# A change to a kernel

A Trainium2 kernel in raw Bass. Each change is traced through the code before it is run; then its result is given, and at the end why.

## The inputs

From the reference program:

~~~python
kernel_name = 'mk_xattn_ffn_d1_seqx_r4_4d04ca'
~~~

The reference program's inputs, by name, type and shape:

~~~text
x: float32 [8, 512, 256]
ctx_1024: float32 [8, 512, 256]
L0_xattn_wq_w: float32 [256, 256]
L0_xattn_wq_b: float32 [256]
L0_xattn_wk_w: float32 [256, 256]
L0_xattn_wk_b: float32 [256]
L0_xattn_wv_w: float32 [256, 256]
L0_xattn_wv_b: float32 [256]
L0_xattn_wo_w: float32 [256, 256]
L0_xattn_wo_b: float32 [256]
L0_ffn_router_w: float32 [8, 256]
L0_ffn_w1: float32 [8, 256, 1024]
L0_ffn_w2: float32 [8, 1024, 256]
~~~

## The kernel

This version passes the check below. Parts that the changes do not touch are left out, as marked.

~~~python
from contextlib import ExitStack
import concourse.bass as bass
from concourse import mybir
F32 = mybir.dt.float32
F16 = mybir.dt.float16
BF16 = mybir.dt.bfloat16
I32 = mybir.dt.int32
U32 = mybir.dt.uint32
ALU = mybir.AluOpType
ACT = mybir.ActivationFunctionType
AX = mybir.AxisListType
P = 128
B, T, D = 8, 512, 256
NH, DH = 16, 16
KC = D // P
TT = T // P
E, HID = 8, 1024
HC = HID // P
N = B * T
REGION = N + P
XW = D
W_CW, W_ID, ROWW = XW, XW + E, XW + E + 1
WSC = 256.0
PARTS = 3
RUNS = ((0, 48, 0, 3), (48, 32, 0, 2), (80, 16, 0, 1))
# ... lines 26 to 38 stand in the diff
    rows_d = nc.dram_tensor("rows_d", [E * REGION, ROWW], F32).ap()
    with ExitStack() as ctx:
        def sb(name, shape, dt=F32):
            return ctx.enter_context(nc.sbuf_tensor(name, shape, dt))
# ... lines 43 to 47 left out
        ident16 = sb("ident16", [P, P], F16)
        tri = sb("tri", [P, P], BF16)
        ones = sb("ones", [P, P], BF16)
        iota_e = sb("iota_e", [P, TT, E])
        region = sb("region", [P, TT, E])
        tok_id = sb("tok_id", [P, B * TT], I32)
        pad_row = sb("pad_row", [P, ROWW])
        wq = sb("wq", [P, KC, D])
# ... lines 56 to 59 left out
        bqk = sb("bqk", [P, 4])
        bvb = sb("bvb", [P, D])
        bob = sb("bob", [P, D])
        xt = sb("xt", [P, TT, D])
        xr = sb("xr", [P, TT, D])
        ct = sb("ct", [P, KC, T])
        xn = sb("xn", [P, TT, D])
# ... lines 67 to 70 left out
        kst = sb("kst", [P, 4, 4, T], BF16)
        vn = sb("vn", [P, TT, D])
        vaug = sb("vaug", [P, 4, TT, 4, 32])
# ... lines 74 to 77 left out
        x1 = sb("x1", [P, TT, D])
        xn2 = sb("xn2", [P, TT, D])
# ... lines 80 to 90 left out
        eps_t = sb("eps_t", [P, 1])
# ... lines 92 to 96 left out
        base = sb("base", [P, 2, E])
        slots = sb("slots", [P, 2 * TT])
        slots_u = sb("slots_u", [P, 2 * TT], U32)
        cnt_i = sb("cnt_i", [P, 4, E], I32)
        cnt_f = sb("cnt_f", [P, 3, E])
        tab = sb("tab_tiles", [P, 2, E + 1], I32)
        wst = sb("wst", [P, 4 * HID])
        wsh = sb("wsh", [P, 8 * HID], F16)
        whl = [sb(f"whl{q}", [P, 8 * HID], F16) for q in range(2)]
        hf = xt[:].rearrange("p a b -> p (a b)")
# ... lines 107 to 113 stand in the diff
        meta_id = sb("meta_id", [P, 1], U32)
        iota_t = sb("iota_t", [P, TN])
        tt_f = wst[:, 0:2 * TN * (E - 1)].rearrange("p (a t e) -> p a t e", a=2, e=E - 1)
        tt_s = wst[:, 2 * HID:2 * HID + 7 * TN].rearrange("p (a t) -> p a t", a=7)
        tile_tab = sb("tile_tab", [P, 2, TN], I32)
        ys = pvs[:, 0:D]
        A = ps("A", [P, 2, T])
# ... lines 121 to 130 stand in the diff
        qk_in = [sem(f"s_qk{g}") for g in range(4)]
        mrow = [sem(f"s_mrow{g}") for g in range(4)]
        wld = [sem(f"s_wld{q}") for q in range(2)]
        def wait(eng, s, value):
            eng.wait_ge(s, value)
            if not isinstance(value, int):
                eng.sem_inc(S["passed"], 1)
        A4 = M[1][:].rearrange("p (q j r) -> p q j r", q=TT, j=4)
        XT16 = M[1][:].bitcast(F16)[:, 0:4 * P]
# ... lines 140 to 143 left out
        def _(sp):
            def load_w(w, src, sem_):
                sp.dma_start(w[:], src.rearrange("(c p) n -> p c n", p=P)).then_inc(sem_, 16)
            def load_x(b):
                sp.dma_start(xt[:], x[bass.ds(b, 1)].rearrange("a (t p) d -> p (a t) d", p=P)).then_inc(S["x_in"], 16)
            def load_ct(b):
                sp.dma_start(ct[:], ctxT[bass.ds(b, 1)].rearrange("a (c p) t -> p (a c) t", p=P)).then_inc(S["ct_in"], 16)
            def store_parts(n, i):
                dst, h = scr[i // 2], i % 2
                for c in range(PARTS):
                    wait(sp, (S["p1"], S["p2"], S["p3"])[c], 4 * n + ORDER.index(i) + 1)
                    at = c if i < 2 else PARTS - 1 - c
                    sp.dma_start(dst[bass.ds(n, 1), 8 * h:8 * h + 8, at].rearrange("a h d t -> (a h) d t"),
                                 parts[:, i, c, :]).then_inc(st_part[i], 16)
            def load_stack(n, g, first):
# ... lines 159 to 162 left out
                for st, src, runs in ((qst, scr[0], RUNS), (kst, scr[1], KRUNS)):
                    for r0, nr, c0, c1 in runs:
                        sp.dma_start(st[r0:r0 + nr, g],
                                     src[bass.ds(n, 1), 4 * g:4 * g + 4, c0:c1].rearrange("a h c d t -> (c d) (a h) t")
                                     ).then_inc(qk_in[g], 16)
            def store_x1(t):
                wait(sp, S["x1_s"], 2 * t + 2)
                sp.dma_start(out[bass.ds(t * T, T)].rearrange("(t p) d -> p t d", p=P), x1[:]).then_inc(S["x1_st"], 16)
            def load_xr(t, first):
                if not first:
                    wait(sp, S["x1_s"], 2 * t)
                sp.dma_start(xr[:], x[bass.ds(t, 1)].rearrange("a (t p) d -> p (a t) d", p=P)).then_inc(S["xr_in"], 16)
            def prep(e, first):
                if not first:
                    wait(sp, S["w_l"], 2 * e)
                sp.dma_start(wst[:, 0:2 * HID].rearrange("p (c n) -> p c n", c=KC),
                             w1[bass.ds(e, 1)].rearrange("a (c p) n -> p (a c) n", p=P)).then_inc(S["w_in"], 16)
                sp.dma_start(wst[:, 2 * HID:4 * HID].rearrange("p (c n) -> p c n", c=HC),
                             w2[bass.ds(e, 1)].rearrange("a (c p) n -> p (a c) n", p=P)).then_inc(S["w_in"], 16)
            def prep_out(e):
                wait(sp, S["w_l"], 2 * e + 2)
# ... lines 184 to 193 stand in the diff
            load_w(wo, woT, S["cin"])
            load_w(rw, rwT, S["cin"])
            for i in ORDER[:3]:
                store_parts(0, i)
            load_stack(0, 0, True)
            store_parts(0, ORDER[3])
            wait(sp, S["xn_s"], TT)
            load_x(1)
# ... lines 202 to 205 left out
            def batch(b, first, last):
                n, t = b + 1, b - 1
                if not first:
                    load_xr(t, first=(isinstance(b, int) and b == 1))
                    load_stack(b, 3, False)
                prep(b, first)
                if not last:
                    for i in ORDER[:2]:
                        store_parts(n, i)
                    wait(sp, S["xn_s"], TT * (n + 1))
# ... lines 216 to 220 left out
                if not last:
                    store_parts(n, ORDER[2])
                    load_stack(n, 0, False)
                    store_parts(n, ORDER[3])
# ... lines 225 to 227 left out
                    load_ct((b + 2) % B)
# ... lines 229 to 231 left out
            with sp.Fori(2, B - 1) as b:
                batch(b, False, False)
            batch(B - 1, False, True)
            store_x1(B - 1)
            wait(sp, S["tabs"], 1)
# ... lines 237 to 250 stand in the diff
                e = sp.value_load(tile_tab[0:1, 1, bass.ds(i, 1)], min_val=0, max_val=E - 1)
                wait(sp, S["y_s"], 2 * i + 2)
                sp.dma_start(meta_cw[:], rows_d[bass.ds(at, P), bass.ds(e + W_CW, 1)],
# ... lines 254 to 266 stand in the diff
            def once(instr, k):
                instr.then_inc(S["ponce"], 1)
                wait(pool, S["ponce"], k)
            once(nc.gpsimd.memset(ident[:], 0.0), 1)
# ... lines 271 to 295 stand in the diff
                wait(pool, S["r_s"], k)
                if not first:
                    wait(pool, st_part[i], 48 * n)
                nc.gpsimd.tensor_copy(parts[:, i, 1, :], rest[:, i % 2, :]).then_inc(S["p2"], 1)
                wait(pool, S["p2"], k)
                nc.gpsimd.tensor_tensor(parts[:, i, 2, :], rest[:, i % 2, :], parts[:, i, 1, :],
                                        ALU.subtract).then_inc(S["p3"], 1)
            def values(n, g, first):
                wait(pool, S["v_sb"], 2 * n + 2)
                if not first:
                    wait(pool, S["pv"], 16 * (n - 1) + 4 * (g + 1))
                c = slice(4 * DH * g, 4 * DH * g + 4 * DH)
                nc.gpsimd.tensor_tensor(vaug[:, g, :, :, 0:DH], vn[:, :, c].rearrange("p t (h d) -> p t h d", h=4),
                                        bvb[:, c].rearrange("p (a h d) -> p a h d", a=1, h=4)
                                        .to_broadcast([P, TT, 4, DH]), ALU.add).then_inc(S["vaug_s"], 1)
            def expert_low(e, k):
                wait(pool, S["w_h"], 16 * e + 8 * k + 8)
                a, hi, lo = wst[:, 2 * HID * k:2 * HID * k + 2 * HID], 4 * HID * k, 4 * HID * k + 2 * HID
                nc.gpsimd.tensor_tensor(wsh[:, lo:lo + 2 * HID], a, wsh[:, hi:hi + 2 * HID],
                                        ALU.subtract).then_inc(S["w_l"], 1)
            def residual(t):
                wait(pool, S["xr_in"], 16 * (t + 1))
                nc.gpsimd.tensor_tensor(xr[:], xr[:], bob[:].rearrange("p (a d) -> p a d", a=1).to_broadcast([P, TT, D]),
                                        ALU.add).then_inc(S["xb"], 1)
            def rows(t, first):
                wait(pool, S["xn2_s"], TT * (t + 1))
                if not first:
                    wait(pool, S["sct"], 128 * t)
                nc.gpsimd.tensor_copy(row16[:, :, 0:D], xn2[:]).then_inc(S["xh"], 1)
                wait(pool, S["xh"], t + 1)
                nc.gpsimd.tensor_tensor(row16[:, :, D:2 * D], xn2[:], row16[:, :, 0:D], ALU.subtract).then_inc(S["xl"], 1)
                nc.gpsimd.tensor_copy(row[:, :, W_ID].bitcast(I32), tok_id[:, bass.ds(t * TT, TT)]).then_inc(S["idw"], 1)
            def scatter(t):
                wait(pool, S["slot"], t + 1)
                wait(pool, S["cw_s"], t + 1)
                wait(pool, S["xl"], t + 1)
                wait(pool, S["idw"], t + 1)
                for c in range(2):
                    for tt in range(TT):
                        pool.indirect_dma_start(
                            rows_d, bass.IndirectOffsetOnAxis(slots_u[:, c * TT + tt:c * TT + tt + 1], axis=0),
# ... lines 337 to 342 stand in the diff
                n, t = b + 1, b - 1
                if not first:
                    values(b, 3, False)
                    residual(t)
                if not last:
                    for i in ORDER:
                        split(n, i, False)
                if not first:
                    wait(pool, S["wprep"], 16 * b)
                expert_low(b, 0)
                if not first:
                    rows(t, first=(isinstance(b, int) and b == 1))
# ... lines 355 to 373 left out
            wait(pool, S["wprep"], 16 * E)
            wait(pool, S["tabs"], 1)
            wait(pool, S["x1_st"], 16 * B)
            def expert(e, q, first, last=False):
                lo = pool.value_load(tab[0:1, 0, bass.ds(e, 1)], min_val=0, max_val=MAXT - 1)
                hi = pool.value_load(tab[0:1, 0, bass.ds(e + 1, 1)], min_val=1, max_val=MAXT)
                if not first and not last:
                    wait(pool, S["s2"], lo)
                    load_weights(e + 1, 1 - q)
                with pool.Fori(lo, hi) as i:
                    wait(pool, S["y_s"], 2 * i + 4)
# ... lines 385 to 391 left out
            expert(E - 2, 0, False)
            expert(E - 1, 1, False, True)
        @block.scalar
# ... lines 395 to 403 stand in the diff
                nc.scalar.activation(lnv[:, k], mv[:, k, :, 1], ACT.Ln, bias=eps_t[:, 0:1]).then_inc(ls, 1)
                act.wait_ge(ls, n + 1)
                nc.scalar.activation(nt[:, k, 0], lnv[:, k], ACT.Exp, scale=-0.5).then_inc(ys_, 1)
            def xnT_copy(n, c, first):
                act.wait_ge(S["xnT_ps"], 2 * n + c + 1)
                if not first and c == 0:
                    act.wait_ge(S["qk_ps"], 4 * n)
                copy(xnT[:, c], M[1][:]).then_inc(S["xnT_sb"], 1)
            def part1(n, i, first, m=2):
                order = ORDER.index(i)
                act.wait_ge(S["qk_ps"], 4 * n + order + 1)
                if not first:
                    act.wait_ge(st_part[i], 48 * n)
                nc.scalar.activation(parts[:, i, 0, :], M[m][:], ACT.Identity, bias=bqk[:, i:i + 1]).then_inc(S["p1"], 1)
            def v_copy(n, h, first, m=2):
                act.wait_ge(S["v_ps"], 2 * n + h + 1)
                if not first and h == 0:
                    act.wait_ge(S["vaug_s"], 4 * n)
                copy(vn[:, 2 * h:2 * h + 2], rows_of(m)).then_inc(S["v_sb"], 1)
            def pv_copy(G, first=False):
# ... lines 424 to 426 left out
                copy(pvs[:], PV[:]).then_inc(S["pve"], 1)
            def attnT_copy(t, c, first):
# ... lines 429 to 431 left out
                copy(attnT[:, c], M[1][:]).then_inc(S["attnT_sb"], 1)
            def xn2T_copy(t, c, first):
# ... lines 434 to 436 left out
                copy(xn2T[:, c], M[1][:]).then_inc(S["xn2T_sb"], 1)
            def lgT_copy(t, first):
                act.wait_ge(S["lgT_ps"], t + 1)
                if not first:
                    act.wait_ge(S["lg_ps"], t)
                copy(lgT[:], M[2][0:E, :]).then_inc(S["lgT_sb"], 1)
# ... lines 443 to 447 left out
            def max_rows(G, g):
                act.wait_ge(S["neg"], 2 * G + 2)
                for c in range(2):
                    act.dma_start(qst[KS + c:KS + c + 1, g].rearrange("a h t -> a (h t)"),
                                  mneg[:, c, :]).then_inc(mrow[g], 16)
            def expert_high(e, c, first):
                if c == 0:
                    act.wait_ge(S["w_in"], 32 * (e + 1))
                    if not first:
                        act.wait_ge(S["wprep"], 16 * e)
                at = T * c + (2 * HID if c >= 4 else 0)
                a = wst[:, T * c:T * c + T]
                nc.scalar.activation(a, a, ACT.Copy, scale=WSC).then_inc(S["w_h"], 1)
                act.wait_ge(S["w_h"], 16 * e + 2 * c + 1)
                copy(wsh[:, at:at + T], a).then_inc(S["w_h"], 1)
            def batch(b, first, last):
# ... lines 464 to 479 stand in the diff
                    if s == 3 and not first:
                        attnT_copy(t, 1, second)
                    if s % 4 == 2 and not (last and s == 14):
# ... lines 483 to 494 stand in the diff
                    for j in range(4):
                        k = (16 * b + s) * 4 + j
                        act.wait_ge(S["b_done"], k + 1)
# ... lines 498 to 504 left out
                    end(s)
            rstd(0, 0)
            part1(0, 2, True, 2)
# ... lines 508 to 513 stand in the diff
            v_copy(0, 1, True, 0)
            max_rows(0, 0)
            batch(0, True, False)
            batch(1, False, False)
            with act.Fori(2, B - 1) as b:
                batch(b, False, False)
            batch(B - 1, False, True)
            t = B - 1
            pv_copy(4 * B - 1)
            attnT_copy(t, 0, False)
            attnT_copy(t, 1, False)
            rstd(t, 1)
            xn2T_copy(t, 0, False)
            xn2T_copy(t, 1, False)
# ... lines 528 to 542 stand in the diff
            def stats_of(src, n, k, tt, wait):
                if wait is not None:
                    dve.wait_ge(*wait)
                v.bn_stats(stats[:, k, tt], src[:, tt]).then_inc(S[("bn", "bn2")[k]], 1)
            def aggregate(n, k):
                for tt in range(TT):
                    wait(dve, S[("bn", "bn2")[k]], TT * n + tt + 1)
                    v.bn_aggr(mv[:, k, tt], stats[:, k, tt]).then_inc(S[("ag", "ag2")[k]], 1)
            def newton(n, k, step):
                y, a, b_, c_, r = (nt[:, k, m] for m in range(5))
                nw = S[("nw", "nw2")[k]]
                if step == 0:
                    dve.wait_ge(S[("y0", "y02")[k]], n + 1)
                    v.tensor_tensor(a, y, y, ALU.mult).then_inc(nw, 1)
                    return
                dve.wait_ge(nw, 4 * n + step)
                if step == 1:
                    v.scalar_tensor_tensor(b_, mv[:, k, :, 1], EPS, a, ALU.add, ALU.mult).then_inc(nw, 1)
                if step == 2:
# ... lines 562 to 572 stand in the diff
                order = ORDER.index(i)
                dve.wait_ge(S["p1"], 4 * n + order + 1)
                if not (first and order < 2):
                    dve.wait_ge(S["p3"], 4 * n + order - 1)
                v.scalar_tensor_tensor(rest[:, i % 2, :], M[m][:], bqk[:, i:i + 1], parts[:, i, 0, :],
                                       ALU.add, ALU.subtract).then_inc(S["r_s"], 1)
# ... lines 579 to 582 left out
            def negate(G):
                dve.wait_ge(S["maxT"], G + 1)
                v.tensor_scalar(mneg[:, 0, :], M[0][0:16, 0:P], -1.0, None, ALU.mult).then_inc(S["neg"], 1)
                dve.wait_ge(S["neg"], 2 * G + 1)
                v.scalar_tensor_tensor(mneg[:, 1, :], M[0][0:16, 0:P], -1.0, mneg[:, 0, :], ALU.mult,
                                       ALU.subtract).then_inc(S["neg"], 1)
            def attend(G, g, b, first):
                dve.wait_ge(S["pvt"], G + 1)
                v.reciprocal(rec[:], A4[:, :, :, DH]).then_inc(S["rec_s"], 1)
                dve.wait_ge(S["rec_s"], G + 1)
                if not first and g == 0:
                    dve.wait_ge(S["attnT_ps"], 2 * b)
                v.tensor_tensor(attn[:, :, 64 * g:64 * g + 64].rearrange("p q (j d) -> p q j d", j=4),
                                A4[:, :, :, 0:DH], rec[:].rearrange("p q (j a) -> p q j a", a=1)
                                .to_broadcast([P, TT, 4, DH]), ALU.mult).then_inc(S["attn_g"], 1)
            def add_residual(t, h, first):
# ... lines 599 to 602 left out
                v.tensor_tensor(x1[:, 2 * h:2 * h + 2], rows_of(2), xr[:, 2 * h:2 * h + 2], ALU.add).then_inc(S["x1_s"], 1)
# ... lines 604 to 640 left out
            def weigh(t, step, first):
# ... lines 642 to 666 left out
                if step == 11:
                    if not first:
                        dve.wait_ge(S["sct"], 128 * t)
# ... lines 670 to 672 left out
            def place(t, step, first):
# ... lines 674 to 683 left out
                if step == 3:
                    i_ = v.tensor_tensor(rt[:, 12], rt[:, 11], rt[:, 4], ALU.mult)
                if step == 4:
                    i_ = v.tensor_tensor(rt[:, 13], rt[:, 11], rt[:, 9], ALU.mult)
                if step == 5:
                    i_ = v.tensor_reduce(slots[:], rt[:, 12:14].rearrange("p a t e -> p (a t) e"), AX.X, ALU.add)
                if step == 6:
                    if not first:
                        dve.wait_ge(S["sct"], 128 * t)
                    v.tensor_copy(slots_u[:], slots[:]).then_inc(S["slot"], 1)
                    return
                if step == 7:
                    i_ = v.tensor_copy(base[:, 1], base[:, 0])
                i_.then_inc(S["plc"], 1)
            def batch(b, first, last):
                n, t = b + 1, b - 1
                second = isinstance(b, int) and b == 1
                def middle(s):
                    if s % 4 == 2 and not (last and s == 14):
# ... lines 703 to 710 stand in the diff
                    if s in QK_STEPS and not last:
# ... lines 712 to 720 stand in the diff
                            place(t, k, second)
                for s in range(STEPS):
# ... lines 723 to 742 stand in the diff
                            for k in range(*WEIGH_AT.get((s, j), (0, 0))):
                                weigh(t, k, second)
                            for k in range(*PLACE_AT.get((s, j), (0, 0))):
                                place(t, k, second)
# ... lines 747 to 749 left out
            for tt in range(TT):
                stats_of(xt, 0, 0, tt, (S["x_in"], 16))
            aggregate(0, 0)
# ... lines 753 to 762 stand in the diff
                if h == 3:
                    negate(0)
            batch(0, True, False)
            batch(1, False, False)
            with dve.Fori(2, B - 1) as b:
                batch(b, False, False)
            batch(B - 1, False, True)
            t = B - 1
            attend(4 * B - 1, 3, t, False)
            add_residual(t, 0, False)
            add_residual(t, 1, False)
            for j in range(TT):
                stats_of(x1, t, 1, j, (S["x1_s"], 2 * t + 2))
# ... lines 776 to 778 left out
            normalise(xn2, x1, t, 1, (S["xl"], t))
# ... lines 780 to 786 left out
            def link(i_):
                nonlocal kf
                kf += 1
                i_.then_inc(S["fin"], 1)
                dve.wait_ge(S["fin"], kf)
            dve.wait_ge(S["plc"], (PT - 1) * B)
# ... lines 793 to 801 left out
            v.tensor_copy(tab[:, 1, 0:E], cnt_i[:, 0]).then_inc(S["tabs"], 1)
            def over_tiles(a):
                return a.rearrange("p (a e) -> p a e", a=1).to_broadcast([P, TN, E - 1])
            dve.wait_ge(S["w_l"], 2 * E)
# ... lines 806 to 816 left out
            v.tensor_copy(tile_tab[:, 1], tt_s[:, 0]).then_inc(S["tabs"], 1)
            dve.wait_ge(S["qk_ps"], 4 * B)
            v.memset(xT[:], 0.0).then_inc(S["xT_s"], 1)
            v.memset(hh, 0.0).then_inc(S["hh_s"], 2)
            v.memset(hl, 0.0).then_inc(S["hl_s"], 2)
            v.memset(ys, 0.0).then_inc(S["y_s"], 2)
            dve.wait_ge(S["xT_s"], 1)
            dve.wait_ge(S["hh_s"], 2)
            dve.wait_ge(S["hl_s"], 2)
            dve.wait_ge(S["tabs"], 1)
            last = dve.value_load(tab[0:1, 0, E:E + 1], min_val=8, max_val=MAXT)
            def xT_copy(i):
                dve.wait_ge(S["t_ps"], i + 1)
                v.tensor_copy(xT[:], XT16).then_inc(S["xT_s"], 1)
            def h_split(i, wait_s2):
                for k in range(2):
                    c = slice(T * k, T * k + T)
                    dve.wait_ge(S["gelu"], 2 * i + k + 3)
                    if wait_s2:
                        dve.wait_ge(S["s2"], i)
                    v.tensor_copy(hh[:, c], hf[:, c]).then_inc(S["hh_s"], 1)
                    dve.wait_ge(S["hh_s"], 2 * i + k + 3)
                    v.tensor_tensor(hl[:, c], hf[:, c], hh[:, c], ALU.subtract).then_inc(S["hl_s"], 1)
            def y_scale(i):
                dve.wait_ge(S["s2"], i + 1)
                dve.wait_ge(S["meta"], 32 * i + 32)
                dve.wait_ge(S["scat"], 16 * i + 16)
                v.tensor_copy(meta_id[:], meta_in[:]).then_inc(S["y_s"], 1)
                v.tensor_scalar(ys, PV[:, 0:D], meta_cw[:, 0:1], 1.0 / WSC, ALU.mult,
                                ALU.mult).then_inc(S["y_s"], 1)
# ... lines 847 to 851 left out
                y_scale(i - 1)
                h_split(i, True)
            y_scale(last - 1)
# ... lines 855 to 861 stand in the diff
                for tt in range(TT):
                    i_ = tr(M[1][:, P * tt:P * tt + P], xn[:, tt, P * c:P * c + P], ident[:])
                i_.then_inc(S["xnT_ps"], 1)
            def qk_piece(n, i, after, m=2):
                if after is not None:
                    pe.wait_ge(*after)
                if i >= 2:
                    pe.wait_ge(S["ct_in"], 16 * (n + 1))
                else:
                    pe.wait_ge(S["xnT_sb"], 2 * n + 2)
                w, src = ((wq, xnT), (wk, ct))[i // 2]
                h = i % 2
                for c in range(KC):
                    i_ = mm(M[m][:], w[:, c, P * h:P * h + P], src[:, c, :], start=(c == 0), stop=(c == KC - 1))
                i_.then_inc(S["qk_ps"], 1)
            def v_piece(n, h, after, m=2):
                pe.wait_ge(*after)
                for q in range(2):
                    t_ = 2 * h + q
                    for c in range(KC):
                        i_ = mm(rows_of(m)[:, q], ct[:, c, P * t_:P * t_ + P], wv[:, c, :], start=(c == 0), stop=(c == KC - 1))
                i_.then_inc(S["v_ps"], 1)
            def max_piece(G, par, after):
                pe.wait_ge(*after)
                pe.wait_ge(S["red"], 16 * G + 16)
                tr(M[0][0:16, 0:P], mx[:, par].rearrange("p h t -> p (h t)"), ident[:]).then_inc(S["maxT"], 1)
# ... lines 888 to 913 left out
            def lgT_piece(t, after):
                pe.wait_ge(*after)
                pe.wait_ge(S["xn2T_sb"], 2 * t + 2)
                for c in range(KC):
                    i_ = mm(M[2][0:E, :], rw[:, c, :], xn2T[:, c, :], start=(c == 0), stop=(c == KC - 1))
                i_.then_inc(S["lgT_ps"], 1)
# ... lines 920 to 964 left out
            def batch(b, first, last):
                n, t = b + 1, b - 1
                second = isinstance(b, int) and b == 1
                def middle(s):
                    if s % 4 == 2 and not (last and s == 14):
                        G = 4 * b + s // 4 + 1
                        after = (S["neg"], 2 * G)
                        if s == 2 and not (first or second):
# ... lines 973 to 980 left out
                    if s == 4 and not last:
                        xnT_piece(n, 0, (S["xnT_sb"], 2) if first else (S["attnT_sb"], 2 * t + 2))
                    if s == 5 and not last:
                        xnT_piece(n, 1, (S["xnT_sb"], 2 * n + 1))
                    if s == 6:
# ... lines 986 to 992 stand in the diff
                def end(s):
                    if s in QK_STEPS and not last:
                        k = QK_STEPS.index(s)
                        after = ((S["v_sb"], 2 * b + 2), (S["r_s"], 4 * n + 1),
                                 (S["r_s"], 4 * n + 2) if first else (S["x1_s"], 2 * t + 2), (S["r_s"], 4 * n + 3))[k]
                        qk_piece(n, ORDER[k], after)
                    if s == 3 and not first:
                        attnT_piece(t, 1, (S["attnT_sb"], 2 * t + 1))
                    if s == 4 and not first:
                        o_piece(t, 0, (S["v_sb"], 2 * b + 2) if last else (S["r_s"], 4 * n + 2))
                    if s == 5 and not first:
                        o_piece(t, 1, (S["x1_s"], 2 * t + 1))
# ... lines 1005 to 1019 stand in the diff
                            score_a(b, s + LEAD, j)
                        score_b(b, s, j, first)
                        if j == 1:
                            middle(s)
                            if not (first and s == 0):
                                values(b, s - 1, first)
# ... lines 1026 to 1038 stand in the diff
                if h == 3:
                    max_piece(0, 0, (S["v_sb"], 2))
            batch(0, True, False)
            batch(1, False, False)
            with pe.Fori(2, B - 1) as b:
                batch(b, False, False)
            batch(B - 1, False, True)
            t = B - 1
            values(B, -1, False)
            pvt_piece(4 * B - 1, (S["attn_g"], 4 * B - 1))
            attnT_piece(t, 0, (S["attn_g"], 4 * B))
            attnT_piece(t, 1, (S["attnT_sb"], 2 * t + 1))
            o_piece(t, 0, (S["lgT_sb"], t))
            o_piece(t, 1, (S["x1_s"], 2 * t + 1))
            xn2T_piece(t, 0, (S["attnT_sb"], 2 * t + 2))
            xn2T_piece(t, 1, (S["xn2T_sb"], 2 * t + 1))
            lgT_piece(t, (S["x1_s"], 2 * t + 2))
# ... lines 1056 to 1062 stand in the diff
                i_.then_inc(S["t_ps"], 1)
            def up(i, q):
                pe.wait_ge(S["xT_s"], i + 2)
                for k in range(2):
                    pe.wait_ge(S["gelu"], 2 * i + k + 1)
                    for m in range(4):
                        hc = 4 * k + m
                        terms = [(wp, c, xp) for c in range(KC) for wp, xp in ((0, 0), (0, 1), (1, 0))]
                        for z, (wp, c, xp) in enumerate(terms):
# ... lines 1072 to 1074 left out
                    i_.then_inc(S["s1"], 1)
            def down(i, q):
                pe.wait_ge(S["y_s"], 2 * i + 2)
                for k in range(2):
                    pe.wait_ge(S["hl_s"], 2 * i + k + 3)
                    for m in range(4):
                        hc = 4 * k + m
                        for z, (hp, wp) in enumerate(((hh, 0), (hh, 1), (hl, 0))):
                            at = (4 + 2 * wp) * HID + D * hc
                            i_ = mm(PV[:, 0:D], hp[:, P * hc:P * hc + P], whl[q][:, at:at + D],
                                    start=(hc == 0 and z == 0), stop=(hc == HC - 1 and z == 2))
                i_.then_inc(S["s2"], 1)
            pe.wait_ge(S["tabs"], 1)
            pe.wait_ge(S["pve"], 4 * B)
            pe.wait_ge(S["xn2T_sb"], 2 * B)
            pe.wait_ge(S["red"], 64 * B)
# ... lines 1091 to 1110 left out
                expert(pair, 0, False)
                expert(pair, 1, False)
            last = pe.value_load(tab[0:1, 0, E:E + 1], min_val=8, max_val=MAXT)
            down(last - 1, 1)
# ... lines 1115 to 1123 stand in the diff
def kernel(x, ctx_1024, L0_xattn_wq_w, L0_xattn_wq_b, L0_xattn_wk_w, L0_xattn_wk_b, L0_xattn_wv_w, L0_xattn_wv_b,
           L0_xattn_wo_w, L0_xattn_wo_b, L0_ffn_router_w, L0_ffn_w1, L0_ffn_w2):
    import numpy as np
    import concourse.bacc as bacc
    from concourse.bass_utils import run_bass_kernel_spmd
    arrays = {
        "x": x, "ctxT": np.transpose(np.asarray(ctx_1024), (0, 2, 1)),
        "wqT": np.asarray(L0_xattn_wq_w).T, "wkT": np.asarray(L0_xattn_wk_w).T,
        "wvT": np.asarray(L0_xattn_wv_w).T, "woT": np.asarray(L0_xattn_wo_w).T,
        "bq": L0_xattn_wq_b, "bk": L0_xattn_wk_b, "bv": L0_xattn_wv_b, "bo": L0_xattn_wo_b,
# ... lines 1134 to 1141 left out
    out = nc.dram_tensor("out_rows", (N + P, D), F32, kind="ExternalOutput").ap()
# ... lines 1143 to 1145 left out
~~~

## The check

Each version is built for the chip and then run in the instruction-level simulator with its race detector on. The run must end, and the outputs must be finite and agree with the reference within bounds. A version can fail by a data race, a semaphore race, a deadlock, NaN or inf, wrong values, a read of memory that it has not written, or a refusal by the build. The simulator fills memory that was never written with NaN and refuses most reads of bytes that still belong to an earlier tile.

## Change 1, to the kernel above

~~~diff
--- before.py
+++ after.py
@@ -26,13 +26,13 @@
 KRUNS = ((0, 48, 0, 3), (48, 32, 1, 3), (80, 16, 2, 3))
 ORDER = (2, 3, 0, 1)
 KS, KM = 96, 98
-QK_STEPS = (1, 2, 6, 7)
+QK_STEPS = (1, 3, 6, 7)
 HIGH_STEPS = (4, 5, 6, 7, 8, 10, 11, 13)
 STEPS = 16
 LEAD = 6
 EPS = 1e-5
 MAXT = 2 * N // P + E
-TN = MAXT + 2
+TN = MAXT + 3
 def build(nc, x, ctxT, wqT, wkT, wvT, woT, bq, bk, bv, bo, rwT, w1, w2, out):
     scr = [nc.dram_tensor(f"scr_{n}", [B, NH, PARTS, DH, T], BF16).ap() for n in "qk"]
     wsp = nc.dram_tensor("wsp", [E, P, 8 * HID], F16).ap()
@@ -107,7 +107,8 @@
         hh = xnT[:].rearrange("p a b -> p (a b)").bitcast(F16)[:, 0:HID]
         hl = xnT[:].rearrange("p a b -> p (a b)").bitcast(F16)[:, HID:2 * HID]
         xrow = sb("xrow", [P, XW])
-        xrow16 = xrow[:].bitcast(F16)
+        xrow2 = xn[:, 0]
+        xrow16 = xrow2.bitcast(F16)
         xT = sb("xT", [P, 4 * P], F16)
         meta_cw = sb("meta_cw", [P, 1])
         meta_in = sb("meta_in", [P, 1], U32)
@@ -121,10 +122,10 @@
         Bp = ps("Bp", [P, 2, T])
         PV = ps("PV", [P, T])
         M = [ps(f"M{m}", [P, T]) for m in range(3)]
-        names = """consts cin cin_k c_exp x_in xr_in ct_in bn ag lnv_s y0 nw xn_s xnT_ps xnT_sb qk_ps p1 r_s p2 p3
+        names = """consts cin cin_k cin_q c_exp x_in xr_in ct_in bn ag lnv_s y0 nw xn_s xnT_ps xnT_sb qk_ps p1 r_s p2 p3
             v_ps v_sb vaug_s a_done red b_done exp pv pve pvt rec_s attn_g attnT_ps attnT_sb o_ps x1_s xb x1_st
             bn2 ag2 lnv2 y02 nw2 xn2_s xh xl xn2T_ps xn2T_sb lgT_ps lgT_sb lg_ps rtc ex mask_s cw_s rank_ps slot
-            idw sct maxT neg fin fin2 tabs padd w_in w_s w_h w_l wst_s wprep xrow_in t_ps xT_s s1 gelu hh_s hl_s s2 y_s
+            idw sct maxT neg fin fin2 tabs padd w_in w_s w_h w_l wst_s wprep xrow_in xrow_s t_ps xT_s s1 gelu hh_s hl_s s2 y_s
             meta scat outinit ponce wgt plc passed""".split()
         S = {k: sem("s_" + k) for k in names}
         st_part = [sem(f"s_st{i}") for i in range(4)]
@@ -184,10 +185,9 @@
                 sp.dma_start(wsp[bass.ds(e, 1)].rearrange("a p n -> p (a n)"), wsh[:]).then_inc(S["wprep"], 16)
             load_w(wk, wkT, S["cin_k"])
             load_ct(0)
-            load_x(0)
-            for i, (bias, h) in enumerate(((bq, 0), (bq, 1), (bk, 0), (bk, 1))):
-                sp.dma_start(bqk[:, i:i + 1], bias[h * P:h * P + P].rearrange("(p a) -> p a", a=1)).then_inc(S["cin_k"], 16)
-            load_w(wq, wqT, S["cin"])
+            for i, bias in enumerate((bk, bq)):
+                sp.dma_start(bqk[:, 2 - 2 * i:4 - 2 * i], bias.rearrange("(h p) -> p h", p=P),
+                             allow_slow_non_contiguous=True).then_inc(S["cin_k"], 16)
             load_w(wv, wvT, S["cin"])
             for t_, bias in ((bvb, bv), (bob, bo)):
                 sp.dma_start(t_[:], bias.rearrange("(a n) -> a n", a=1).to_broadcast([P, D])).then_inc(S["cin"], 16)
@@ -237,14 +237,12 @@
             for e in range(E):
                 c = sp.value_load(tab[0:1, 1, e:e + 1], min_val=0, max_val=N)
                 sp.dma_start(rows_d[bass.ds(c + e * REGION, P)], pad_row[:]).then_inc(S["padd"], 16)
-            wait(sp, S["padd"], 16 * E)
             wait(sp, S["tabs"], 2)
-            wait(sp, S["sct"], 16 * 2 * TT * B)
             def row_at(i):
                 return sp.value_load(tile_tab[0:1, 0, bass.ds(i, 1)], min_val=0, max_val=E * REGION - P)
-            def load_row(i):
-                at = row_at(i)
-                wait(sp, S["xT_s"], i + 1)
+            def load_row(i, at):
+                if not isinstance(i, int) or i:
+                    wait(sp, S["xrow_s"], i)
                 sp.dma_start(xrow[:], rows_d[bass.ds(at, P), 0:XW]).then_inc(S["xrow_in"], 16)
             def load_meta(i):
                 at = row_at(i)
@@ -254,13 +252,17 @@
                              allow_slow_non_contiguous=True).then_inc(S["meta"], 16)
                 sp.dma_start(meta_in[:], rows_d[bass.ds(at, P), W_ID:W_ID + 1].bitcast(U32),
                              allow_slow_non_contiguous=True).then_inc(S["meta"], 16)
-            load_row(0)
-            load_row(1)
+            at0, at1, at2 = (row_at(i) for i in range(3))
             last = sp.value_load(tab[0:1, 0, E:E + 1], min_val=8, max_val=MAXT)
+            wait(sp, S["padd"], 16 * E)
+            wait(sp, S["sct"], 16 * 2 * TT * B)
+            load_row(0, at0)
+            load_row(1, at1)
+            load_row(2, at2)
             with sp.Fori(0, last) as i:
-                load_row(i + 2)
+                load_row(i + 3, row_at(i + 3))
                 load_meta(i)
-            wait(sp, S["xrow_in"], last * 16 + 32)
+            wait(sp, S["xrow_in"], last * 16 + 48)
             wait(sp, S["scat"], last * 16 + 16)
         @block.gpsimd
         def _(pool):
@@ -271,25 +273,25 @@
             once(nc.gpsimd.affine_select(out=ident[:], in_=ident[:], compare_op=ALU.not_equal, fill=1.0, base=0,
                                          pattern=[[-1, P]], channel_multiplier=1), 2)
             once(nc.gpsimd.tensor_copy(ident16[:], ident[:]), 3)
-            once(nc.gpsimd.memset(ones[:], 1.0), 4)
+            once(nc.gpsimd.memset(eps_t[:], EPS), 4)
+            once(nc.gpsimd.memset(ones[:], 1.0), 5)
             once(nc.gpsimd.affine_select(out=tri[:], in_=ones[:], compare_op=ALU.is_ge, fill=0.0, base=-1,
-                                         pattern=[[1, P]], channel_multiplier=-1), 5)
+                                         pattern=[[1, P]], channel_multiplier=-1), 6)
+            once(nc.gpsimd.memset(kst[KS:KM], 1.0), 7)
+            wait(pool, S["cin_q"], 16)
+            once(nc.gpsimd.tensor_scalar(wq[:], wq[:], DH ** -0.5, None, ALU.mult), 8)
+            wait(pool, S["cin_k"], 16 * 3)
+            nc.gpsimd.tensor_scalar(bqk[:, 0:2], bqk[:, 0:2], DH ** -0.5, None, ALU.mult).then_inc(S["consts"], 1)
+            once(nc.gpsimd.memset(vaug[:], 1.0), 9)
             once(nc.gpsimd.iota(iota_e[:], [[0, TT], [1, E]], base=0, channel_multiplier=0,
-                                allow_small_or_imprecise_dtypes=True), 6)
-            once(nc.gpsimd.iota(tok_id[:], [[P, B * TT]], base=0, channel_multiplier=1), 7)
-            once(nc.gpsimd.memset(pad_row[:], 0.0), 8)
-            once(nc.gpsimd.iota(pad_row[:, W_ID:W_ID + 1].bitcast(I32), [[1, 1]], base=N, channel_multiplier=1), 9)
-            once(nc.gpsimd.memset(kst[KS:KM], 1.0), 10)
-            once(nc.gpsimd.memset(vaug[:], 1.0), 11)
-            once(nc.gpsimd.memset(base[:], 0.0), 12)
-            once(nc.gpsimd.memset(eps_t[:], EPS), 13)
-            once(nc.gpsimd.tensor_scalar(region[:], iota_e[:], float(REGION), None, ALU.mult), 14)
+                                allow_small_or_imprecise_dtypes=True), 10)
+            once(nc.gpsimd.iota(tok_id[:], [[P, B * TT]], base=0, channel_multiplier=1), 11)
+            once(nc.gpsimd.memset(pad_row[:], 0.0), 12)
+            once(nc.gpsimd.iota(pad_row[:, W_ID:W_ID + 1].bitcast(I32), [[1, 1]], base=N, channel_multiplier=1), 13)
+            once(nc.gpsimd.memset(base[:], 0.0), 14)
+            once(nc.gpsimd.tensor_scalar(region[:], iota_e[:], float(REGION), None, ALU.mult), 15)
             once(nc.gpsimd.iota(iota_t[:], [[1, TN]], base=0, channel_multiplier=0,
-                                allow_small_or_imprecise_dtypes=True), 15)
-            wait(pool, S["cin"], 16 * 6)
-            wait(pool, S["cin_k"], 16 * 5)
-            once(nc.gpsimd.tensor_scalar(wq[:], wq[:], DH ** -0.5, None, ALU.mult), 16)
-            nc.gpsimd.tensor_scalar(bqk[:, 0:2], bqk[:, 0:2], DH ** -0.5, None, ALU.mult).then_inc(S["consts"], 1)
+                                allow_small_or_imprecise_dtypes=True), 16)
             pool.dma_start(out[N:N + P], pad_row[:, 0:D]).then_inc(S["scat"], 16)
             def split(n, i, first):
                 k = 4 * n + ORDER.index(i) + 1
@@ -337,6 +339,7 @@
                             row[:, tt, :], None).then_inc(S["sct"], 16)
             for i in ORDER:
                 split(0, i, True)
+            wait(pool, S["cin"], 16 * 5)
             for g in range(4):
                 values(0, g, True)
             def batch(b, first, last):
@@ -395,9 +398,11 @@
         def _(act):
             def copy(dst, src):
                 return nc.scalar.activation(dst, src, ACT.Copy)
+            act.dma_start(xt[:], x[0:1].rearrange("a (t p) d -> p (a t) d", p=P)).then_inc(S["x_in"], 16)
+            act.dma_start(wq[:], wqT.rearrange("(c p) n -> p c n", p=P)).then_inc(S["cin_q"], 16)
             act.preload_act_table_set("natural_log_exp_and_others")
-            act.wait_ge(S["consts"], 1)
-            act.wait_ge(S["cin_k"], 16 * 5)
+            act.wait_ge(S["ponce"], 4)
+            act.wait_ge(S["cin_k"], 16 * 3)
             def rstd(n, k):
                 agg, ls, ys_ = ((S["ag"], S["lnv_s"], S["y0"]), (S["ag2"], S["lnv2"], S["y02"]))[k]
                 act.wait_ge(agg, TT * (n + 1))
@@ -464,16 +469,16 @@
                 n, t = b + 1, b - 1
                 second = isinstance(b, int) and b == 1
                 def middle(s):
-                    if s == 1 and not last:
+                    if s == 2 and not last:
                         rstd(n, 0)
                     if s == 3 and not first:
                         attnT_copy(t, 0, second)
                     if s in (4, 5) and not last:
                         xnT_copy(n, s - 4, False)
-                    if s == 7 and not first:
-                        rstd(t, 1)
                     if s == 9 and not first:
                         xn2T_copy(t, 0, second)
+                    if s == 10 and not first:
+                        lgT_copy(t, second)
                 def end(s):
                     if s in QK_STEPS and not last:
                         part1(n, ORDER[QK_STEPS.index(s)], False)
@@ -483,12 +488,12 @@
                         max_rows(4 * b + s // 4 + 1, (s // 4 + 1) % 4)
                     if s == 9 and not first:
                         xn2T_copy(t, 1, second)
-                    if s == 10 and not first:
-                        lgT_copy(t, second)
-                    if s == 12 and not first:
+                    if s == 6 and not first:
+                        rstd(t, 1)
+                    if s == 11 and not first:
                         router_exp(t, second)
-                    if s in (12, 14) and not last:
-                        v_copy(n, s // 2 - 6, False)
+                    if s in (14, 15) and not last:
+                        v_copy(n, s - 14, False)
                     if s in HIGH_STEPS:
                         expert_high(b, HIGH_STEPS.index(s), first)
                 for s in range(STEPS):
@@ -508,6 +513,7 @@
             part1(0, 3, True, 0)
             for c in range(KC):
                 xnT_copy(0, c, True)
+            act.wait_ge(S["consts"], 1)
             part1(0, 0, True, 2)
             part1(0, 1, True, 0)
             v_copy(0, 0, True, 2)
@@ -528,15 +534,24 @@
             lgT_copy(t, False)
             router_exp(t, False)
             act.wait_ge(S["xn_s"], TT * B)
+            act.wait_ge(S["xnT_ps"], 2 * B)
             nc.scalar.activation(warm[:], eps_t[:, 0:1], ACT.Gelu).then_inc(S["gelu"], 2)
             act.wait_ge(S["tabs"], 1)
             last = act.value_load(tab[0:1, 0, E:E + 1], min_val=8, max_val=MAXT)
+            def row_copy(i):
+                act.wait_ge(S["xrow_in"], 16 * i + 16)
+                if not isinstance(i, int) or i:
+                    act.wait_ge(S["t_ps"], i)
+                copy(xrow2, xrow[:]).then_inc(S["xrow_s"], 1)
+            row_copy(0)
+            row_copy(1)
             with act.Fori(0, last) as i:
                 for k in range(2):
                     act.wait_ge(S["s1"], 2 * i + k + 1)
                     act.wait_ge(S["hl_s"], 2 * i + k + 1)
                     nc.scalar.activation(hf[:, T * k:T * k + T], A[:, k, :], ACT.Gelu,
                                          scale=1.0 / WSC).then_inc(S["gelu"], 1)
+                row_copy(i + 2)
         @block.vector
         def _(dve):
             v = nc.vector
@@ -562,11 +577,11 @@
                     v.tensor_scalar(c_, b_, -0.5, 1.5, ALU.mult, ALU.add).then_inc(nw, 1)
                 if step == 3:
                     v.tensor_tensor(r, y, c_, ALU.mult).then_inc(nw, 1)
-            def normalise(dst, src, n, k, wait):
+            def normalise(dst, src, n, k, wait, tiles=range(TT)):
                 dve.wait_ge(S[("nw", "nw2")[k]], 4 * n + 4)
                 if wait is not None:
                     dve.wait_ge(*wait)
-                for tt in range(TT):
+                for tt in tiles:
                     v.tensor_scalar(dst[:, tt], src[:, tt], mv[:, k, tt, 0:1], nt[:, k, 4, tt:tt + 1],
                                     ALU.subtract, ALU.mult).then_inc(S[("xn_s", "xn2_s")[k]], 1)
             def part_rest(n, i, first, m=2):
@@ -703,8 +718,8 @@
                         negate(4 * b + s // 4 + 1)
                     if s == 2 and not first:
                         attend(4 * b - 1, 3, t, False)
-                    if s in (6, 10, 14):
-                        attend(4 * b + s // 4 - 1, s // 4 - 1, b, first)
+                    if s in (6, 11, 14):
+                        attend(4 * b + s // 4 - 1 + (s == 11), s // 4 - 1 + (s == 11), b, first)
                 def end(s):
                     if s == 3 and not last:
                         normalise(xn, xt, n, 0, (S["xnT_ps"], 2 * n))
@@ -712,9 +727,9 @@
                         part_rest(n, ORDER[QK_STEPS.index(s)], False)
                     if s in (4, 5) and not first:
                         add_residual(t, s - 4, second)
-                    if s == 8 and not first:
-                        normalise(xn2, x1, t, 1, None if second else (S["xl"], t))
-                    if s == 11 and not first:
+                    if s == 7 and not first:
+                        normalise(xn2, x1, t, 1, None if second else (S["xl"], t), range(3))
+                    if s == 10 and not first:
                         route(t, 0)
                     if s == 15 and not first:
                         for k in range(4, PT):
@@ -723,20 +738,22 @@
                     for j in range(4):
                         if not last or s + LEAD < STEPS:
                             reduce(b, s + LEAD, j)
-                        if s == 0 and not last:
+                        if s == 1 and not last:
                             stats_of(xt, n, 0, j, (S["x_in"], 16 * (n + 1)) if j == 0 else None)
-                        if s == 1 and j == 0 and not last:
+                        if s == 2 and j == 0 and not last:
                             aggregate(n, 0)
-                        if s == 2 and not last:
+                        if s == 3 and not last:
                             newton(n, 0, j)
                         if s == 5 and j >= 2 and not first:
                             stats_of(x1, t, 1, j - 2, (S["x1_s"], 2 * t + 1))
                         if s == 6 and j < 2 and not first:
                             stats_of(x1, t, 1, j + 2, (S["x1_s"], 2 * t + 2))
-                        if s == 7 and j == 0 and not first:
+                        if s == 6 and j == 3 and not first:
                             aggregate(t, 1)
-                        if s == 8 and not first:
+                        if s == 7 and not first:
                             newton(t, 1, j)
+                        if s == 8 and j == 0 and not first:
+                            normalise(xn2, x1, t, 1, None, range(3, TT))
                         if not first:
                             for k in range(*ROUTE_AT.get((s, j), (0, 0))):
                                 route(t, k)
@@ -753,10 +770,12 @@
             for k in range(4):
                 newton(0, 0, k)
             normalise(xn, xt, 0, 0, None)
-            dve.wait_ge(S["cin_k"], 16 * 5)
-            dve.wait_ge(S["consts"], 1)
+            dve.wait_ge(S["cin_k"], 16 * 3)
             for i, m in zip(ORDER, (2, 0, 2, 0)):
+                if i == ORDER[2]:
+                    dve.wait_ge(S["consts"], 1)
                 part_rest(0, i, True, m)
+            dve.wait_ge(S["ponce"], 16)
             for h in range(LEAD):
                 for j in range(4):
                     reduce(0, h, j)
@@ -855,7 +874,7 @@
         @block.tensor
         def _(pe):
             mm, tr = nc.tensor.matmul, nc.tensor.transpose
-            pe.wait_ge(S["cin_k"], 16 * 5)
+            pe.wait_ge(S["cin_k"], 16 * 3)
             def xnT_piece(n, c, after):
                 pe.wait_ge(*after)
                 pe.wait_ge(S["xn_s"], TT * (n + 1))
@@ -986,7 +1005,9 @@
                         pvt_piece(4 * b, (S["attnT_sb"], 2 * t + 2) if last else (S["xnT_sb"], 2 * n + 2))
                     if s == 9 and not first:
                         xn2T_piece(t, 0, (S["attn_g"], 4 * b + 1))
-                    if s == 10:
+                    if s == 10 and not first:
+                        lgT_piece(t, (S["x1_s"], 2 * t + 2) if last else (S["r_s"], 4 * n + 4))
+                    if s == 11:
                         pvt_piece(4 * b + 1, (S["attn_g"], 4 * b + 1) if first else (S["xn2T_sb"], 2 * t + 2))
                     if s == 14:
                         pvt_piece(4 * b + 2, (S["attn_g"], 4 * b + 2))
@@ -1005,15 +1026,13 @@
                     if s == 9 and not first:
                         xn2T_piece(t, 1, (S["xn2T_sb"], 2 * t + 1))
                     if s == 10 and not first:
-                        lgT_piece(t, (S["x1_s"], 2 * t + 2) if last else (S["r_s"], 4 * n + 4))
-                    if s == 11 and not first:
                         lg_piece(t, (S["neg"], 2 * (4 * b + 3) + 2))
-                    if s == 12 and not last:
+                    if s == 14 and not last:
                         v_piece(n, 0, (S["r_s"], 4 * n + 4) if first else (S["lgT_sb"], t + 1))
-                    if s == 14 and not last:
-                        v_piece(n, 1, (S["v_sb"], 2 * n + 1))
                     if s == 14 and not first:
                         rank_piece(t, None if last else (S["neg"], 2 * (4 * b + 4) + 2))
+                    if s == 15 and not last:
+                        v_piece(n, 1, (S["v_sb"], 2 * n + 1))
                 for s in range(STEPS):
                     for j in range(4):
                         if not last or s + LEAD < STEPS:
@@ -1026,13 +1045,16 @@
                     end(s)
             qk_piece(0, 2, None, 2)
             qk_piece(0, 3, None, 0)
-            pe.wait_ge(S["consts"], 1)
+            pe.wait_ge(S["ponce"], 6)
             for c in range(KC):
                 xnT_piece(0, c, (S["xn_s"], TT) if c == 0 else (S["xnT_sb"], 1))
+            pe.wait_ge(S["consts"], 1)
             qk_piece(0, 0, (S["r_s"], 1), 2)
             qk_piece(0, 1, (S["r_s"], 2), 0)
+            pe.wait_ge(S["cin"], 16 * 5)
             v_piece(0, 0, (S["r_s"], 3), 2)
             v_piece(0, 1, (S["r_s"], 4), 0)
+            pe.wait_ge(S["ponce"], 9)
             for h in range(LEAD):
                 for j in range(4):
                     score_a(0, h, j)
@@ -1056,7 +1078,7 @@
             lg_piece(t, (S["slot"], t))
             rank_piece(t)
             def turn(i):
-                pe.wait_ge(S["xrow_in"], 16 * i + 16)
+                pe.wait_ge(S["xrow_s"], i + 1)
                 pe.wait_ge(S["xT_s"], i + 1)
                 for c in range(4):
                     i_ = tr(XT16[:, P * c:P * c + P], xrow16[:, P * c:P * c + P], ident16[:])
@@ -1115,9 +1137,9 @@
 RT = 15
 WT = 12
 PT = 8
-ROUTE_AT = {(12, 0): (1, 3), (12, 1): (3, 5), (12, 2): (5, 7), (12, 3): (7, 9), (13, 0): (9, 11), (13, 1): (11, 13),
-            (13, 2): (13, 15)}
-WEIGH_AT = {(13, 3): (0, 2), (14, 0): (2, 4), (14, 1): (4, 5), (14, 2): (5, 7), (14, 3): (7, 8), (15, 0): (8, 10),
+ROUTE_AT = {(11, 0): (1, 2), (11, 1): (2, 3), (11, 2): (3, 4), (11, 3): (4, 5), (12, 0): (5, 7), (12, 1): (7, 8),
+            (12, 2): (8, 10), (12, 3): (10, 11), (13, 0): (11, 12), (13, 1): (12, 13), (13, 2): (13, 15)}
+WEIGH_AT = {(13, 3): (0, 1), (14, 0): (1, 3), (14, 1): (3, 4), (14, 2): (4, 6), (14, 3): (6, 8), (15, 0): (8, 10),
             (15, 1): (10, 12)}
 PLACE_AT = {(15, 2): (0, 2), (15, 3): (2, 4)}
 _INS = ["x", "ctxT", "wqT", "wkT", "wvT", "woT", "bq", "bk", "bv", "bo", "rwT", "w1", "w2"]
~~~

### Trace

1. The hunks in order.
- Constants: QK_STEPS second entry 2 to 3; TN = MAXT + 3.
- `xrow2 = xn[:, 0]`; `xrow16` now views xn bytes. New semaphores cin_q and xrow_s.
- SP prologue: x and wq loads leave SP; bqk comes in two DMAs on cin_k; cin loses one load.
- SP tail: three row loads, each later one gated by xrow_s; padd and sct waits moved down; final count +48.
- Pool prologue: constants reordered; wq and bqk scaling earlier; cin wait now before `values(0, ...)`.
- ACT: issues the x and wq loads; rstd, lgT_copy, router_exp, v_copy change steps; `row_copy` added.
- DVE: normalise gets a tile range; attend of step 10 goes to 11; stats, aggregate, newton, route shift steps.
- PE: ponce waits; lgT, pvt, lg and v pieces shift steps; turn waits xrow_s.
- Tables ROUTE_AT and WEIGH_AT respread.

2. Sizes. MAXT = 2*4096/128 + 8 = 72, so TN = 75. `tt_f` takes 2*75*7 = 1050 of the 2048 columns before 2*HID, and `tt_s` takes 7*75 = 525 of 2048. The largest index is `i + 3` with i at most 71, so 74, inside 75. SBUF growth is a few bytes per column added to iota_t and tile_tab, plus the two views that cost nothing.

3. Prologue counts. cin_k gets wk, bk, bq: 48, matching `16 * 3`. cin gets wv, bvb, bob, wo, rw: 80, matching `16 * 5` on PE and Pool. cin_q gets wq alone: 16, and Pool waits for it before scaling wq. PE reads wq in `qk_piece(0, 0, ...)` only after consts, which follows the scaling of wq (ponce 8 awaited) and of bqk. Column map: i = 0 gives bk in columns 2:4, i = 1 gives bq in 0:2, agreeing with part index 2, 3 for K and 0, 1 for Q.

4. Does ACT or DVE read bqk while Pool scales it? `part1(0, 2, ...)` and `part1(0, 3, ...)` read columns 2 and 3 while Pool writes 0:2. Columns 0 and 1 are read only after `act.wait_ge(S["consts"], 1)`, and on DVE after the consts wait placed at `i == ORDER[2]`. Disjoint, so closed.

5. Are constants ready? ACT needs eps_t: ponce 4 is the eps memset. PE needs ident (ponce 2) for xnT_piece and waits ponce 6, which also covers tri and ones. Score pieces need the kst rows (ponce 7); PE waits 9. DVE waits 16 before its reduces. x: the ACT queue brings x_in to 16, and SP's `load_x(1)` waits xn_s >= TT, so increments from the two queues do not mix.

6. Batch 0 up to step 10. DVE stats run at s = 1, aggregate at s = 2, j = 0; ACT `rstd(1, 0)` in the middle of s = 2; newton at s = 3 waits y0; normalise at the end of s = 3; PE xnT pieces at s = 4 and 5. QK pieces at 1 and 3 are ORDER[0] and ORDER[1], the K parts, which need ct and not xnT; the Q parts at 6 and 7 come after both xnT pieces. The second has after = (r_s, 4n + 1), met by the part_rest at s = 1. These close.

7. The moved attend. The old line was
`if s in (6, 10, 14): attend(4 * b + s // 4 - 1, s // 4 - 1, b, first)`.
It gives s = 6: (4b, 0); s = 10: 10 // 4 = 2, so (4b + 1, 1); s = 14: 14 // 4 = 3, so (4b + 2, 2).
The new line is
`if s in (6, 11, 14): attend(4 * b + s // 4 - 1 + (s == 11), s // 4 - 1 + (s == 11), b, first)`.
For s = 11, is 11 // 4 one less than 10 // 4, so that a correction is owed? 11 // 4 = 2, the same as 10 // 4. With the added 1 the call is attend(4b + 2, 2), not attend(4b + 1, 1). At s = 14 the call is again attend(4b + 2, 2). Group 1 is never handled.

8. What does that call wait for? `dve.wait_ge(S["pvt"], G + 1)` with b = 0 and G = 2 asks for pvt >= 3. PE's calls in batch 0 are pvt_piece(0) at s = 6, pvt_piece(1) at s = 11 with after (attn_g, 1), and `pvt_piece(4 * b + 2, (S["attn_g"], 4 * b + 2))` at s = 14, that is attn_g >= 2. The body of pvt_piece is left out; the G + 1 waits of attend go with one increment per piece.

9. By hand. DVE s = 6: attend(0, 0) waits pvt >= 1, met by pvt_piece(0), and attn_g becomes 1. PE s = 11: attn_g >= 1 holds, so pvt reaches 2. DVE s = 11: waits pvt >= 3. PE s = 14: the third piece waits attn_g >= 2. attn_g is incremented only by attend's last instruction, and DVE stands at the wait in front of it. The printed waits close a cycle: DVE on pvt from PE's third piece, PE on attn_g from DVE.

10. Can anything else release it? In the printed lines attn_g appears as an increment only in attend, and no semaphore is cleared. DVE's stream runs in program order past its own wait, so attend at s = 14 cannot come first. No other pvt_piece is called in the batch before s = 14. The cycle forms in `batch(0, True, False)`, whatever the schedule, since the indices are fixed in the code.

11. Remaining places. In the expert tail, `row_copy(0)` and `row_copy(1)` feed turn through xrow_s; `load_row(2, at2)` waits xrow_s >= 2, and row_copy(i) waits t_ps >= i before overwriting xrow2, so PE's read of row i - 1 is done. In xn, the earlier readers are the xnT transposes; ACT waits `xnT_ps, 2 * B` ahead. Three normalise tiles at s = 7 plus one at s = 8 total TT, keeping xn2_s counts; newton at s = 7 follows the rstd at the end of s = 6. lgT_piece moves to the middle of s = 10, with lgT_copy also there, and lg_piece at its end. None of these is reached before step 9's stall except in the prologue and the first eleven steps, where no unordered access was found. Engine semaphores are awaited on completion.

12. Weighing. The prologue and early steps of batch 0 should run cleanly, and the sizes and operand types look acceptable. The certain fault is the `(s == 11)` correction: DVE waits for pvt 3 while PE needs attn_g 2 before it can produce it. Missing group 1 would also give wrong values, but the stall comes first. The forecast is a deadlock in batch 0 at step 11 on DVE, and 14 on PE.

Verdict before the run: it deadlocks (chance of passing: 3 in 100).

### Result

The version deadlocked.

~~~text
DeadlockException: Deadlock detected!
simulate(): machine quiescent with 20 timeline(s) still parked — deadlock:
  core 0 I-1630: parked on SemWait { wait: SyncWait { sync_type: semaphore, id: 126, ant_name: Some("s_b_done"), wait_mode: sem_ge_imm, wait_value: Some(49), wait_reg: None }, receive_overhead_ns: 4 }
  core 0 I-177: parked on SemWait { wait: SyncWait { sync_type: semaphore, id: 121, ant_name: Some("s_v_ps"), wait_mode: sem_ge_imm, wait_value: Some(4), wait_reg: None }, receive_overhead_ns: 0 }
  core 0 I-2962: parked on SemWait { wait: SyncWait { sync_type: semaphore, id: 130, ant_name: Some("s_pvt"), wait_mode: sem_ge_imm, wait_value: Some(3), wait_reg: None }, receive_overhead_ns: 7 }
[cut]
~~~

## Trying a fix

Steps 7 to 9 found this fault. The message parks DVE on s_pvt at 3; ACT's s_b_done at 49 is head step 12, j = 0, of batch 0. The list is cut. The repair must restore group 1 at step 11, where the diff moved it.

~~~diff
--- before.py
+++ after.py
@@ -720,5 +720,5 @@
                         attend(4 * b - 1, 3, t, False)
                     if s in (6, 11, 14):
-                        attend(4 * b + s // 4 - 1 + (s == 11), s // 4 - 1 + (s == 11), b, first)
+                        attend(4 * b + s // 4 - 1, s // 4 - 1, b, first)
                 def end(s):
                     if s == 3 and not last:
~~~

Since 11 // 4 is 2, the call becomes attend(4b + 1, 1), which waits for pvt 4b + 2, supplied by PE's piece at step 11. It raises attn_g to 4b + 2, which the piece at step 14 needs, and all four groups are written once. The remaining risk lies in what the stall hid: the respread router steps and the new row_copy chain, whose printed counts close, with some waits left out. Chance of passing: 87 in 100.

The patched version passed the check.

The pass confirms that attending group 1 at step 11 lets the run end with right values; it does not prove any other hunk alone, and the patched version was not run on a chip. The patch cures the fault: it removes only the two corrections, adds no wait and gives up no part of the change, since the call stays at step 11. No other printed place has the slip.

## Why change 1 failed

A wait must not need an increment that itself needs a later instruction of the waiting engine; the rule comes from the code. Before the change, step 10 attended group 1, whose piece the Tensor stream called at the same step without needing that call. A chip would hang too (not run): the Trainium skill's page on debugging hangs lists unsatisfiable semaphore waits as a cause.

The trace in hindsight. Step 7 decided it by evaluating 11 // 4, and step 8 gave the exact wait, pvt >= 3, that the message shows.

Step 12 is false in "at step 11 on DVE, and 14 on PE". ACT's parked wait shows that PE had not completed the first score of s = 12, so PE never reached its s = 14 piece. The cycle of step 9 would close there in any case, but PE stopped earlier, likely for a reduction from the stopped DVE.

Step 1 is inexact where it says that `lgT_copy` and the lgT piece change steps: both stay at s = 10 and move from `end` to `middle`, as step 11 says.

Step 8 leaned on the left-out body of `pvt_piece` for one increment per piece; the patched version's pass agrees with that. Its pass also supports, in the simulator only, the closings of steps 2 to 6 and 11.

To carry over. When a call is moved to another step and its index comes from an integer division of the step, evaluate the old and new expressions at both steps, then check that the wait built from that index can be met by pieces the other engine issues without needing this call or any later instruction of the waiting engine.
